# A change to a kernel

A Trainium2 kernel in raw Bass. Each change is traced through the code before it is run; then its result is given, and at the end why.

## The inputs

From the reference program:

~~~python
kernel_name = 'mk_seq_preln_d1_jaxref_r8_549cf1'
_drawn_inputs = setup_inputs
def setup_inputs(seed: int=0):
    np.random.seed(seed)
    _w = jnp.asarray
    def _L0_attn_setup():
        import jax, jax.numpy as jnp
        import numpy as np
        EPS = 1e-05
        HEADS = 16
        DIM_HEAD = 64
        SCALE = DIM_HEAD ** (-0.5)
        def _layernorm(x, g, b):
            mu = jnp.mean(x, axis=-1, keepdims=True)
            var = jnp.var(x, axis=-1, keepdims=True)
            return (x - mu) * jax.lax.rsqrt(var + EPS) * g + b
        key = jax.random.key(seed)
        ks = jax.random.split(key, 4)
        b, n, dim = (2, 256, 128)
        inner = HEADS * DIM_HEAD
        x = jax.random.normal(ks[0], (b, n, dim), dtype=jnp.float32)
        Wq = jax.random.normal(ks[1], (dim, inner), dtype=jnp.float32) * dim ** (-0.5)
        Wkv = jax.random.normal(ks[2], (dim, 2 * DIM_HEAD), dtype=jnp.float32) * dim ** (-0.5)
        Wo = jax.random.normal(ks[3], (inner, dim), dtype=jnp.float32) * inner ** (-0.5)
        return {'x': x, 'ln1_g': jnp.ones((dim,), jnp.float32), 'ln1_b': jnp.zeros((dim,), jnp.float32), 'Wq': Wq, 'Wkv': Wkv, 'Wo': Wo, 'ln2_g': jnp.ones((dim,), jnp.float32), 'ln2_b': jnp.zeros((dim,), jnp.float32)}
    _L0_attn_in = _L0_attn_setup()
    def _L0_ffn_setup():
        import jax, jax.numpy as jnp
        import numpy as np
        H = 128
        F = 512
        E = 8
        TOP_K = 2
        B, S = (1, 256)
        key = jax.random.key(seed)
        k0, k1, k2, k3 = jax.random.split(key, 4)
        hidden_states = jax.random.normal(k0, (B, S, H), dtype=jnp.float32)
        gate_w = jax.random.normal(k1, (E, H), dtype=jnp.float32) * 0.02
        gate_up_w = jax.random.normal(k2, (E, 2 * F, H), dtype=jnp.float32) * 0.02
        down_w = jax.random.normal(k3, (E, H, F), dtype=jnp.float32) * 0.02
        return {'hidden_states': hidden_states, 'gate_w': gate_w, 'gate_up_w': gate_up_w, 'down_w': down_w}
    _L0_ffn_in = _L0_ffn_setup()
    _d = {'L0_attn_x': _L0_attn_in['x'], 'L0_attn_ln1_g': _L0_attn_in['ln1_g'], 'L0_attn_ln1_b': _L0_attn_in['ln1_b'], 'L0_attn_Wq': _L0_attn_in['Wq'], 'L0_attn_Wkv': _L0_attn_in['Wkv'], 'L0_attn_Wo': _L0_attn_in['Wo'], 'L0_attn_ln2_g': _L0_attn_in['ln2_g'], 'L0_attn_ln2_b': _L0_attn_in['ln2_b'], 'L0_ffn_gate_w': _L0_ffn_in['gate_w'], 'L0_ffn_gate_up_w': _L0_ffn_in['gate_up_w'], 'L0_ffn_down_w': _L0_ffn_in['down_w']}
    _x0 = _d['L0_attn_x']
    _d['L0_attn_x'] = jax.random.normal(jax.random.fold_in(jax.random.key(seed), 1), (4, 512, 128), dtype=_x0.dtype)
    del _x0
    return _d
def setup_inputs(seed=0):
    import zlib
    import numpy as np
    out = dict(_drawn_inputs(seed))
    spreads = {'L0_attn_ln1_g': (1.0, 0.2),
     'L0_attn_ln1_b': (0.0, 0.1),
     'L0_attn_ln2_g': (1.0, 0.2),
     'L0_attn_ln2_b': (0.0, 0.1)}
    factors = {'L0_ffn_gate_w': 8.0, 'L0_ffn_gate_up_w': 8.0, 'L0_ffn_down_w': 8.0}
    for name, (base, spread) in spreads.items():
        noise = np.random.default_rng([zlib.crc32(name.encode()), seed]).standard_normal(out[name].shape)
        drawn = base * np.exp(spread * noise) if base else spread * noise
        out[name] = jnp.asarray(drawn.astype(out[name].dtype))
    for name, factor in factors.items():
        out[name] = (out[name] * factor).astype(out[name].dtype)
    return out
~~~

## The kernel

This version passes the check below. Parts that the changes do not touch are left out, as marked.

~~~python
from contextlib import ExitStack
import concourse.bass as bass
from concourse import mybir
F32 = mybir.dt.float32
F32R = mybir.dt.float32r
U32 = mybir.dt.uint32
ALU = mybir.AluOpType
ACT = mybir.ActivationFunctionType
AX_X = mybir.AxisListType.X
P = 128
HEADS = 16
DH = 64
EPS = 1e-5
UH = 8
UP = UH // 2
JT = 4
TOP_K = 2
Q_SLOTS = 10
SUM_SLOTS = 6
RAW_SLOTS = 5
SPREAD = 32
LOW_ROW = 32
# ... lines 23 to 25 left out
    def place(slot, order, kind, u, a):
        placed.append((slot, order, (kind, u, a)))
# ... lines 28 to 50 left out
    for n, (head, _) in enumerate(shifts(units)):
        place(FIRST_SHIFT_AT[n] if n < 2 else JT * head - lead + 1, 3, "SHIFT", n, 0)
    for u in range(units):
        after = slots * (u + 1)
# ... lines 55 to 68 left out
MAX_LEAD = 6
IN_STEPS = ("STAT0", "APPLY0", "XT", "XL", "K", "KL", "V", "VC")
IN_AT = (5, 14, 18, 18, 21, 22, 25, 26)
AFTER_AT = (29, 30, 33, 43, 51, 52, 54, 54, 55, 57, 58, 60, 63, 67, 69, 82, 84, 86, 88)
LATE_AFTER_AT = (29, 30, 33, 41, 45, 47, 48, 48, 49, 50, 52, 53, 54, 55, 56, 58, 59, 60, 61)
PV_AT = (6, 8, 9, 11)
NORM_AT = (14, 17, 19, 22)
OUT_LAG = 5
RECIP_STEPS = ("SUMS", "SPREAD", "RECIP", "GATHER")
RECIP_AT = (6, 6, 9, 9)
SUM_AT = (-7, 5)
LAST_SUM_AT = (-7, 4)
LAST_STEPS = (("SUMS", 0), ("SPREAD", 0), ("RECIP", 0), ("GATHER", 0), ("NORM", 0), ("NORM", 1), ("OUT", 0),
              ("NORM", 2), ("OUT", 1), ("NORM", 3), ("OUT", 2), ("OUT", 3))
FIRST_Q_AT = (-3, 3)
FIRST_SHIFT_AT = (-7.5, 2)
FIRST_V_AT = 5
LATER = 8
VECTOR_HEADS = (7,)
WQ_PAIRS = (0, 1, 2, 4, 8)
BUSY = {"start": 20, "K": 8, "MAX": 5, "V": 3, "rows": 1}
def shifts(units):
    return [(0, 2), (2, 2)] + [(head, 4) for head in range(4, units * UH, 4)]
EXPERTS = 8
SLOT = P
ROW = P + 2
NOWHERE = 1 << 20
LIST_TILES = (9, 8)
FIRST_TILES = sum(LIST_TILES)
RAW_TILES = 6
EARLY_ROWS = 2
OPEN = 3
EARLY_SENDS = 0
AFTER_STEPS = ("YT", "YSTAT", "YADD", "XSTAT", "XNORM", "X3T", "LOGIT", "CHOOSE0", "CHOOSE1", "CHOOSE2",
               "CHOOSE3", "CHOOSE4", "CHOOSE5", "RANK", "PLACE", "LIST0", "LIST1", "LIST2", "LIST3")
def kernel_body(nc, x, ln1_g, ln1_b, wq, wkv, wo, ln2_g, ln2_b, gate_wT, gate_upT, downT,
                              eye, head_rows, sum_rows, low_parts, lower, out):
    NB, S, D = x.shape
    T = NB * S
    TPB = S // P
    E = gate_wT.shape[1]
    F = gate_upT.shape[2] // 2
    FC = F // P
    UNITS = NB * HEADS // UH
    PAIRS = HEADS // 2
    SCALE = float(DH) ** -0.5
# ... lines 115 to 117 left out
    sorted_rows = nc.dram_tensor("sorted_rows", [(E + 1) * T, ROW], F32).ap()
    parts = nc.dram_tensor("parts", [TOP_K * T, P], F32).ap()
    NT = (TOP_K * T + E * (SLOT - 1)) // SLOT
    REST = NT - FIRST_TILES
    JS = T // SLOT
    for count, batches in ((LIST_TILES[0], NB - 2), (FIRST_TILES, NB - 1)):
        assert count * SLOT < TOP_K * batches * S - E * (SLOT - 1) + SLOT
    LB = NB - 1
    FILLS = (E + 1) * T // S
# ... lines 127 to 130 left out
    with ExitStack() as whole:
        def sb(stack, name, shape, dt=F32):
            return stack.enter_context(nc.sbuf_tensor(name, shape, dt))
        def ps(stack, name, shape):
            return stack.enter_context(nc.psum_tensor(name, shape, F32))
        def sem(name):
            return whole.enter_context(nc.semaphore(name))
# ... lines 138 to 152 left out
        before = sb(whole, "before", [P, P])
# ... lines 154 to 237 left out
        def tile_in(k):
            return k if k < FIRST_TILES else FIRST_TILES + (k - FIRST_TILES) // 2
        def tiles_with(k):
            return sum(tile_in(n) == tile_in(k) for n in range(NT))
        count = {"dve": 0, "pool": 0, "ln": 0, "ln_pool": 0, "ln_dve": 0}
        def link(dve, ins):
            ins.then_inc(dve_own, 1)
            count["dve"] += 1
            dve.wait_ge(dve_own, count["dve"])
        def link_pool(pool, ins):
            ins.then_inc(pool_own, 1)
            count["pool"] += 1
            pool.wait_ge(pool_own, count["pool"])
# ... lines 251 to 253 left out
        def ln_moments(dve, tile):
            if count["ln_dve"]:
                dve.wait_ge(ln_rstd, count["ln_dve"])
            count["ln_dve"] += 1
            for t in range(TPB):
                last = nc.vector.bn_stats(stats[:, t, :], tile[:, t, :])
            link(dve, last)
            for t in range(TPB):
                last = nc.vector.bn_aggr(moments[:, t, :], stats[:, t, :])
            last.then_inc(ln_stats, 1)
        def ln_rsqrt(pool, twice=False):
            scale, add = (1.0 + EPS, EPS * EPS) if twice else (1.0, EPS)
            count["ln_pool"] += 1
            pool.wait_ge(ln_stats, count["ln_pool"])
            if count["ln_pool"] >= 2:
                pool.wait_ge(*applied[count["ln_pool"] - 2])
            nc.gpsimd.tensor_scalar(neg_mean[:, :], moments[:, :, 0], -1.0, 1.0, ALU.mult, ALU.mult)
            link_pool(pool, nc.gpsimd.tensor_scalar(var_eps[:, :], moments[:, :, 1], scale, add, ALU.mult, ALU.add))
            link_pool(pool, nc.gpsimd.tensor_tensor(rstd[:, :], var_eps[:, :], minus_half[:, :], ALU.pow))
            nc.gpsimd.tensor_tensor(offset[:, :], neg_mean[:, :], rstd[:, :], ALU.mult).then_inc(ln_rstd, 1)
        def ln_apply(act, dst, src, tiles=range(TPB)):
            count["ln"] += 1
            act.wait_ge(ln_rstd, count["ln"])
            for t in tiles:
                last = nc.scalar.activation(dst[:, t, :], src[:, t, :], ACT.Identity, bias=offset[:, t:t + 1],
                                            scale=rstd[:, t:t + 1])
            return last
        def after_bank_read(kind, b):
            return {"YT": (z_ready, b + 1), "X3T": (x3T_ready, b + 1), "LOGIT": (logit_less, b + 1),
                    "RANK": (rank_read, b + 1)}[kind]
# ... lines 284 to 337 left out
        def add_offset(pool, b):
            tiles = x1[:, b * TPB:(b + 1) * TPB, :]
            pool.wait_ge(xn_ready, b + 2)
            pool.wait_ge(consts2_in, 64)
            nc.gpsimd.tensor_tensor(tiles, tiles, b2[:, :].unsqueeze(1).broadcast_to([P, TPB, P]),
                                    ALU.add).then_inc(x1_offset, 1)
# ... lines 344 to 366 left out
        def send_rows(i):
            n, t = divmod(i, TPB)
            nc.gpsimd.indirect_dma_start(
                out=sorted_rows, out_offset=bass.IndirectOffsetOnAxis(ap=place_i[:, n, t:t + 1], axis=0),
                in_=xr[:, n, t, :], in_offset=None, bounds_check=E * T - 1,
                oob_is_err=False).then_inc(rows_sent, 16)
        def last_norms(dve, kind, tiles, bank):
            def moments_of(tile):
                for t in range(TPB):
                    last = nc.vector.bn_stats(stats[:, t, :], tile[:, t, :])
                link(dve, last)
                for t in range(TPB):
                    last = nc.vector.bn_aggr(moments[:, t, :], stats[:, t, :])
                link(dve, last)
                nc.vector.tensor_scalar(var_eps[:, :], moments[:, :, 1], EPS, None, ALU.add).then_inc(ln_stats, 1)
                count["ln_dve"] += 1
                link(dve, nc.vector.tensor_scalar(neg_mean[:, :], moments[:, :, 0], -1.0, None, ALU.mult))
# ... lines 384 to 533 left out
        def load_expert(pe, k):
            tile_expert.append(pe.value_load(tile_at[0:1, 0, k:k + 1], min_val=0, max_val=E - 1))
        def load_gate_up(sp, e):
            sp.dma_start(raw_w[:, e * 2 * F:(e + 1) * 2 * F], gate_upT[e]).then_inc(w_in[e], 16)
        def load_rows(sp, k, dst):
            at = sp.value_load(tile_at[0:1, 1, k:k + 1], min_val=0, max_val=(E + 1) * T - SLOT)
            sp.dma_start(dst, sorted_rows[bass.ds(at, SLOT), :]).then_inc(xs_in[tile_in(k)], 16)
# ... lines 541 to 550 left out
        def vector_sums(head):
            return head // UH == last_unit and head % UH in VECTOR_HEADS
        gpsimd_heads = [h for h in range(UNITS * UH) if not vector_sums(h)]
        vector_heads = [h for h in range(UNITS * UH) if vector_sums(h)]
        vec_sum = sem("vec_sum")
        def sums_done(eng, heads):
            eng.wait_ge(head_sum, sum(h < heads for h in gpsimd_heads))
            if any(h < heads for h in vector_heads):
                eng.wait_ge(vec_sum, sum(h < heads for h in vector_heads))
        def tail_vector(dve, kind, u, a):
            if kind == "RECIP":
# ... lines 562 to 568 left out
            if kind == "NORM":
# ... lines 570 to 574 left out
                nc.vector.tensor_tensor(ao[:, k % 2, :], sum_ps[:, :], raw[:, k % RAW_SLOTS, :],
                                        ALU.mult).then_inc(ao_ready, 1)
        def tail_sync(sp, kind, u):
            if kind == "SPREAD":
# ... lines 579 to 584 left out
            if kind == "GATHER":
# ... lines 586 to 588 left out
                else:
                    sp.wait_ge(consts_set, 1)
                for part in range(2):
                    sp.dma_start(rhl[part * LOW_ROW:part * LOW_ROW + UH, :].bitcast(F32),
                                 halves[:, part, :].bitcast(F32)).then_inc(rhl_in, 16)
        def tail_scalar(act, kind, u, a):
            if kind == "SUMS":
# ... lines 596 to 599 left out
            if kind == "RAW":
# ... lines 601 to 604 left out
                nc.scalar.activation(raw[:, k % RAW_SLOTS, :], pv_ps[:, :], ACT.Copy).then_inc(raw_ready, 1)
            if kind == "OUT" and (u * UP + a) % PAIRS == PAIRS - 1:
                b = (u * UP + a) // PAIRS
                act.wait_ge(out_mm, PAIRS * (b + 1))
# ... lines 609 to 613 left out
        def tail_tensor(pe, kind, u, a):
            b = u // 2
            if kind == "SUM":
                k = 2 * u + a
                sums_done(pe, 4 * (k + 1))
                if a == 0 and u >= 1:
                    pe.wait_ge(ao_ready, u * UP)
                for i in range(4):
                    last = nc.tensor.matmul(sum_ps[32 * i:32 * i + 32, :],
                                            sumsel[:, a, :],
                                            psums[:, (4 * k + i) % SUM_SLOTS, :],
                                            start=(a == 0), stop=(a == 1), skip_group_check=True)
                last.then_inc(sum_mm, 1)
            if kind == "NORM":
                k = u * UP + a
                pe.wait_ge(rhl_in, 32 * (u + 1))
                if k >= 1:
                    pe.wait_ge(ao_ready, k)
                nc.tensor.matmul(sum_ps[:, :], headsel[:, a, :], rhl[:, :], start=True,
                                 stop=True).then_inc(norm_mm, 1)
            if kind == "OUT":
                k = u * UP + a
                c = k % PAIRS
                pe.wait_ge(ao_ready, k + 1)
                if k == 0:
                    pe.wait_ge(wo_in, 16)
                if c == 0 and b >= 1:
                    pe.wait_ge(y_ready, b)
                nc.tensor.matmul(y_ps[:, :], wof[:, c, :], ao[:, k % 2, :], start=c == 0,
                                 stop=c == PAIRS - 1).then_inc(out_mm, 1)
        last_pv = max(n for n, step in enumerate(steps) if step[0] == "PV")
        tail_steps = [step for step in steps[last_pv:] if step[0] in ("RAW", *RECIP_STEPS, "NORM", "OUT")]
        assert all(step in tail_steps or step[0] in ("PV", "SUM") for step in steps[last_pv:])
        steps = [step for step in steps if step not in tail_steps]
        with ExitStack() as att:
            q_hl = sb(att, "q_hl", [P, Q_SLOTS, S], F32R)
            q_hm = sb(att, "q_hm", [P, Q_SLOTS, S], F32R)
            xh = sb(att, "xh", [P, 2, S], F32R)
            xl = sb(att, "xl", [P, 2, S], F32R)
            wqh = sb(att, "wqh", [P, HEADS * DH], F32R)
            wql = sb(att, "wql", [P, HEADS * DH], F32R)
            gcol = sb(att, "gcol", [P, 1])
            bcol = sb(att, "bcol", [P, 1])
            xn = x3
            xnT = z[:, :, :].rearrange("p t d -> p (t d)")
            khh = sb(att, "khh", [P, 2, S], F32R)
            kly = sb(att, "kly", [P, 2, S], F32R)
            v = sb(att, "v", [P, 2, TPB, DH])
            wkh = sb(att, "wkh", [P, P], F32R)
            wkl = sb(att, "wkl", [P, P], F32R)
            wvh = sb(att, "wvh", [P, DH], F32R)
            wvl = sb(att, "wvl", [P, DH], F32R)
            rowmax = sb(att, "rowmax", [P, 2, 4 * JT])
            less_max = sb(att, "less_max", [P, 2, 32], F32R)
            mrow = sb(att, "mrow", [32, 2, P], F32R)
            prob = sb(att, "prob", [P, 4, JT, S])
            fold = sb(att, "fold", [P, 2, S])
            blank = raw_w[:, 0:TPB * ROW].rearrange("p (t c) -> p t c", c=ROW)
            idle_rows = q_hm[:, Q_SLOTS - 1, :]
            wq_raw = prob[:, 0, 0:2, :].rearrange("p a s -> p (a s)")
            wk_raw = prob[:, 1, 0, 0:P]
            wv_raw = prob[:, 1, 0, P:P + DH]
            hs_raw = raw[:, RAW_SLOTS - 1, :].rearrange("p (u n) -> p u n", n=P)
            max_ps = ps(att, "max_ps", [P, 2, S])
            s_ps = ps(att, "s_ps", [P, 2, S])
            blank_set = sem("blank_set")
            mrow_in = [sem(f"mrow_in{n}") for n in range(2)]
            def rows_came(eng, n):
                eng.wait_ge(mrow_in[n % 2], 16 * sum(heads // 2 for _, heads in shift_heads[n % 2:n + 1:2]))
            def k_bank(b):
                return pv_ps if b == 0 else q_ps
            block = att.enter_context(nc.Block())
            @block.sync
            def _(sp):
                sp.dma_start(x1[:, 0:TPB, :], x_t[0]).then_inc(x1_in[0], 16)
                for dst, src in ((ident[:, :], eye), (gcol[:, :], ln1_g.rearrange("(p o) -> p o", o=1)),
                                 (bcol[:, :], ln1_b.rearrange("(p o) -> p o", o=1)),
                                 (sumsel[:, :, :], sum_rows)):
                    sp.dma_start(dst, src).then_inc(consts_in, 16)
                sp.dma_start(wk_raw[:, 0:DH], wkv[:, 0:DH]).then_inc(wkv_in, 16)
                sp.dma_start(wk_raw[:, DH:P], wkv[:, 0:DH]).then_inc(wkv_in, 16)
                sp.dma_start(wv_raw, wkv[:, DH:2 * DH]).then_inc(wkv_in, 16)
                sp.dma_start(wq_raw, wq).then_inc(wq_in, 16)
                sp.dma_start(wof[:, :, :], wo.rearrange("(c p) n -> p c n", p=P)).then_inc(wo_in, 16)
                for half in range(2):
                    for part in range(2):
                        row = part * LOW_ROW + half * UH // 2
                        sp.dma_start(hs_raw[row:row + UH // 2, :, :],
                                     head_rows[half + 2 * part:P:32, :, :]).then_inc(hs_in, 16)
                for b in range(1, NB):
                    sp.dma_start(x1[:, b * TPB:(b + 1) * TPB, :], x_t[b]).then_inc(x1_in[b], 16)
                for dst, src in ((g2[:, :], ln2_g.partition_broadcast(P)), (b2[:, :], ln2_b.partition_broadcast(P)),
                                 (gw[:, :], gate_wT), (tri[:, :, :], lower)):
                    sp.dma_start(dst, src).then_inc(consts2_in, 16)
                for kind, u, a in steps:
                    tail_sync(sp, kind, u)
                    if kind == "SHIFT":
                        head, heads = shift_heads[u]
                        sp.wait_ge(mrow_ready, u + 1)
                        if head >= Q_SLOTS:
                            sp.wait_ge(score_mm, (head + heads - Q_SLOTS) * JT)
                        for h in range(0, heads, 2):
                            slot = (head + h) % Q_SLOTS
                            first = (head % 4 + h) * JT
# ... lines 718 to 721 left out
                        for n in range(4 * u, min(4 * u + 4, FILLS)):
                            sp.dma_start(sorted_rows[n * S:(n + 1) * S, :].rearrange("(p r) c -> p r c", r=TPB),
                                         blank[:, :, :]).then_inc(rows_filled, 16)
                    if kind == "V" and u == NB - 1:
                        sp.wait_ge(rows_filled, 16 * FILLS)
                        for e in range(E):
# ... lines 728 to 733 left out
            def _(pool):
# ... lines 735 to 737 left out
                def split(raw_ap, high, low, done):
                    link_pool(pool, nc.gpsimd.tensor_scalar(high, raw_ap, 1.0, 1.0, ALU.mult, ALU.mult))
                    nc.gpsimd.tensor_tensor(low, raw_ap, high.bitcast(F32), ALU.subtract).then_inc(done, 1)
                def set_constants(pool):
# ... lines 742 to 748 left out
                    nc.gpsimd.iota(bases[:, :], pattern=[[T, E]], base=0, channel_multiplier=0,
                                   allow_small_or_imprecise_dtypes=True)
                    nc.gpsimd.iota(steps_of[:, :, :], pattern=[[0, E], [SLOT, JS]], base=0,
                                   channel_multiplier=0, allow_small_or_imprecise_dtypes=True)
                    nc.gpsimd.memset(begun[:, :], 0.0)
                    nc.gpsimd.iota(places[:, :], pattern=[[1, REST]], base=0, channel_multiplier=0,
                                   allow_small_or_imprecise_dtypes=True).then_inc(consts_set, 1)
                for kind, u, a in steps:
                    if kind == "STAT0":
                        ln_rsqrt(pool, twice=True)
                    if kind == "STAT0" and u == 0:
                        pool.wait_ge(wkv_in, 48)
                        split(wk_raw, wkh[:, :], wkl[:, :], wkv_split)
                        split(wv_raw, wvh[:, :], wvl[:, :], wkv_split)
                        pool.wait_ge(wq_in, 16)
                        for first, end in zip(WQ_PAIRS, WQ_PAIRS[1:]):
                            part = slice(first * P, end * P)
                            split(wq_raw[:, part], wqh[:, part], wql[:, part], wq_split)
                    if kind == "Q":
                        k = u * UP + a
                        pool.wait_ge(q_hi, 2 * (k + 1))
                        slots = slice(2 * k % Q_SLOTS, 2 * k % Q_SLOTS + 2)
                        nc.gpsimd.tensor_scalar(q_hm[0:DH, slots, :], q_hl[0:DH, slots, :].bitcast(F32),
                                                1.0, 1.0, ALU.mult, ALU.mult).then_inc(q_top, 1)
                        if k == 0:
                            link_pool(pool, nc.gpsimd.memset(headsel[:, :, :].bitcast(F32), 0.0))
                            link_pool(pool, nc.gpsimd.memset(rhl[:, :].bitcast(F32), 0.0))
                            pool.wait_ge(hs_in, 64)
                            for part in range(2):
                                held = slice(part * LOW_ROW, part * LOW_ROW + UH)
                                nc.gpsimd.tensor_scalar(headsel[held, :, :], hs_raw[held, :, :], 1.0, 1.0, ALU.mult,
                                                        ALU.mult).then_inc(headsel_set, 1)
                                pool.wait_ge(headsel_set, part + 1)
                            set_constants(pool)
                    if kind == "EXP" and a % JT == JT - 1:
                        head = u * UH + a // JT
                        if not vector_sums(head):
# ... lines 786 to 794 left out
                            nc.gpsimd.tensor_tensor(psums[:, head % SUM_SLOTS, :], fold[:, 0, :], fold[:, 1, :],
                                                    ALU.add).then_inc(head_sum, 1)
                    if kind == "XL" and u >= 1:
                        pool.wait_ge(xh_ready, u + 1)
                        nc.gpsimd.tensor_tensor(xl[:, u % 2, :], xnT[:, :], xh[:, u % 2, :].bitcast(F32),
                                                ALU.subtract).then_inc(xl_ready, 1)
                    if (kind, u) == ("YT", 0) or (kind == "VC" and u >= 1):
                        add_offset(pool, u)
                    if kind in AFTER_STEPS:
# ... lines 804 to 807 left out
            def _(dve):
                nc.vector.memset(kly[DH:DH + 1, :, :].bitcast(F32), 1.0).then_inc(ones_set, 1)
                link(dve, nc.vector.memset(less_max[:, :, :].bitcast(F32), 0.0))
                for kind, u, a in steps:
                    b = u
                    if kind == "STAT0":
                        dve.wait_ge(x1_in[b], 16)
                        ln_moments(dve, x1[:, b * TPB:(b + 1) * TPB, :])
                    if (kind, u) == ("APPLY0", 0):
                        dve.wait_ge(ln_rstd, 1)
                        for t in range(TPB // 2, TPB):
                            last = nc.vector.tensor_scalar(xn[:, t, :], x1[:, t, :], neg_mean[:, t:t + 1],
                                                           rstd[:, t:t + 1], ALU.add, ALU.mult)
                        last.then_inc(xn_ready, 1)
                    if kind == "XT":
                        dve.wait_ge(x_turned, b + 1)
                        if b == 0:
                            dve.wait_ge(consts_in, 64)
                        else:
                            dve.wait_ge(xh_ready, b)
                            dve.wait_ge(xl_ready, b)
                        nc.vector.tensor_scalar(xnT[:, :], q_ps[:, :], gcol[:, :], bcol[:, :], ALU.mult,
                                                ALU.add).then_inc(xnT_sb, 1)
                    if kind == "XL" and b == 0:
                        dve.wait_ge(xh_ready, 1)
                        nc.vector.tensor_tensor(xl[:, 0, :], xnT[:, :], xh[:, 0, :].bitcast(F32),
                                                ALU.subtract).then_inc(xl_ready, 1)
                    if kind == "KL":
                        dve.wait_ge(kh_ready, b + 1)
                        nc.vector.tensor_tensor(kly[0:DH, b % 2, :], k_bank(b)[0:DH, :],
                                                khh[0:DH, b % 2, :].bitcast(F32),
                                                ALU.subtract).then_inc(kl_ready, 1)
                    if kind == "QLO":
                        for hd in range(2):
                            h = 2 * (u * UP + a) + hd
                            dve.wait_ge(q_hi, h + 1)
                            nc.vector.tensor_tensor(q_hl[DH:P, h % Q_SLOTS, :], q_ps[DH * hd:DH * hd + DH, :],
                                                    q_hl[0:DH, h % Q_SLOTS, :].bitcast(F32),
                                                    ALU.subtract).then_inc(q_lo, 1)
                    if kind == "MAX":
                        k = u * UH * JT + a
                        head, it = divmod(k, JT)
                        group, i = divmod(head, 4)
                        dve.wait_ge(max_mm, k + 1)
                        col = i * JT + it
                        if i == 0 and it == 0 and group >= 2:
                            dve.wait_ge(mrow_ready, group)
                        nc.vector.tensor_reduce(rowmax[:, group % 2, col:col + 1], max_ps[:, k % 2, :], AX_X,
                                                ALU.max).then_inc(max_done, 1)
                    if kind == "SHIFT":
                        head, heads = shift_heads[u]
                        group, i = divmod(head, 4)
                        cols = slice(i * JT, (i + heads) * JT)
                        dve.wait_ge(max_done, (head + heads) * JT)
                        if u >= 2:
                            rows_came(dve, u - 2)
                        link(dve, nc.vector.tensor_scalar(less_max[:, u % 2, cols], rowmax[:, group % 2, cols], -1.0, None,
                                                          ALU.mult))
                        for n in range(P // 32):
                            part = slice(32 * n, 32 * n + 32)
                            last = nc.vector.transpose(mrow[:, u % 2, part].bitcast(F32),
                                                       less_max[part, u % 2, :].bitcast(F32))
                        last.then_inc(mrow_ready, 1)
                    if kind == "EXP" and a % JT >= 1 and vector_sums(u * UH + a // JT):
                        head, jt = u * UH + a // JT, a % JT
                        total = psums[:, head % SUM_SLOTS, :]
                        if jt == 1:
                            dve.wait_ge(sum_mm, (head - SUM_SLOTS) // 4 + 1)
                        dve.wait_ge(exp_done, head * JT + jt + 1)
                        added = nc.vector.tensor_tensor(total, prob[:, head % 4, 0, :] if jt == 1 else total,
                                                        prob[:, head % 4, jt, :], ALU.add)
                        if jt < JT - 1:
                            link(dve, added)
                        else:
                            added.then_inc(vec_sum, 1)
                    tail_vector(dve, kind, u, a)
                    if kind in AFTER_STEPS:
                        after_vector(dve, kind, b, q_ps)
            @block.scalar
            def _(act):
                for kind, u, a in steps:
                    b = u
                    if kind == "APPLY0":
                        if b >= 1:
                            act.wait_ge(x_turned, b)
                        ln_apply(act, xn, x1[:, b * TPB:(b + 1) * TPB, :],
                                 range(TPB // 2 if b == 0 else TPB)).then_inc(xn_ready, 1)
                    if kind == "XT":
                        act.wait_ge(xnT_sb, b + 1)
                        if b >= 2:
                            act.wait_ge(q_mm, (b - 1) * PAIRS)
                        nc.scalar.activation(xh[:, b % 2, :], xnT[:, :], ACT.Copy).then_inc(xh_ready, 1)
                    if kind == "K":
                        act.wait_ge(k_mm, b + 1)
                        nc.scalar.activation(khh[:, b % 2, :], k_bank(b)[:, :], ACT.Copy).then_inc(kh_ready, 1)
                    if kind == "VC":
                        act.wait_ge(v_mm, b + 1)
                        nc.scalar.activation(v[:, b % 2, :, :], q_ps[:, 0:TPB * DH].rearrange("p (t d) -> p t d", d=DH),
                                             ACT.Copy).then_inc(v_ready, 1)
                    if kind == "QHI":
                        k = u * UP + a
                        act.wait_ge(q_mm, k + 1)
                        if 2 * k >= Q_SLOTS:
                            act.wait_ge(score_mm, (2 * k + 2 - Q_SLOTS) * JT)
# ... lines 912 to 914 left out
                    if kind == "EXP":
                        k = u * UH * JT + a
                        head, jt = divmod(k, JT)
                        act.wait_ge(score_mm, k + 1)
                        if k == 0:
                            act.wait_ge(wkv_split, 2)
                            act.wait_ge(wq_split, len(WQ_PAIRS) - 1)
                            act.wait_ge(headsel_set, 2)
                        elif head >= 4 and jt == 0:
                            act.wait_ge(pv_mm, (head - 4) // 2 + 1)
                            if vector_sums(head - 4):
# ... lines 926 to 934 left out
            def _(pe):
                def product(dst, wh, wl, mh, ml, start, stop):
                    nc.tensor.matmul(dst, wh, mh, start=start, stop=False, skip_group_check=True)
                    nc.tensor.matmul(dst, wl, mh, start=False, stop=False, skip_group_check=True)
                    return nc.tensor.matmul(dst, wh, ml, start=False, stop=stop, skip_group_check=True)
                def bank_read(kind, u, a):
                    if kind in AFTER_STEPS:
                        return after_bank_read(kind, u)
                    return {"XT": (xnT_sb, u + 1), "K": (kl_ready, u + 1), "V": (v_ready, u + 1),
                            "Q": (q_lo, 2 * (u * UP + a + 1))}[kind]
                def keep_busy(times):
                    for _ in range(times):
                        nc.tensor.matmul(y_ps[:, :], idle_rows[:, 0:P], idle_rows, start=True, stop=True)
                pe.wait_ge(idle_set, 1)
                keep_busy(BUSY["start"])
                pe.wait_ge(consts_in, 64)
                in_bank = None
                for kind, u, a in steps:
                    b = u // 2
                    if u == 0 and a == 0 and kind in BUSY:
                        keep_busy(BUSY[kind])
                    if kind in ("XT", "K", "V", "Q", "YT", "X3T", "LOGIT", "RANK") and (kind, u) != ("K", 0):
                        if in_bank:
                            pe.wait_ge(*bank_read(*in_bank))
# ... lines 959 to 964 left out
                    if kind == "K":
# ... lines 966 to 968 left out
                        product(k_bank(u)[:, :], wkh[:, :], wkl[:, :], xh[:, u % 2, :], xl[:, u % 2, :],
                                True, True).then_inc(k_mm, 1)
                    if kind == "V":
                        for t in range(TPB):
                            tile = slice(t * P, (t + 1) * P)
                            last = product(q_ps[:, t * DH:(t + 1) * DH], xh[:, u % 2, tile], xl[:, u % 2, tile],
                                           wvh[:, :], wvl[:, :], t == 0, t == TPB - 1)
                        last.then_inc(v_mm, 1)
                    if kind == "Q":
                        c = (u * UP + a) % PAIRS
                        if u * UP + a in WQ_PAIRS[:-1]:
                            pe.wait_ge(wq_split, WQ_PAIRS.index(c) + 1)
                        if u == 0 and a == 0:
                            pe.wait_ge(xl_ready, 1)
                        wcols = slice(c * P, (c + 1) * P)
                        product(q_ps[:, :], wqh[:, wcols], wql[:, wcols], xh[:, b % 2, :], xl[:, b % 2, :],
                                True, True).then_inc(q_mm, 1)
                    if kind == "MAX":
                        i, it = divmod(a, JT)
# ... lines 988 to 992 left out
                        if k >= 2:
                            pe.wait_ge(max_done, k - 1)
                        nc.tensor.matmul(max_ps[:, k % 2, :], q_hl[:, k // JT % Q_SLOTS, it * P:(it + 1) * P],
                                         khh[:, b % 2, :], start=True, stop=True).then_inc(max_mm, 1)
                    if kind == "EXP":
                        k = u * UH * JT + a
# ... lines 999 to 1014 left out
                        nc.tensor.matmul(s_ps[:, k % 2, :], kly[0:DH + 1, b % 2, keys],
                                         q_hm[0:DH + 1, slot, :],
                                         start=False, stop=True).then_inc(score_mm, 1)
                    if kind == "PV":
                        pair, jt = divmod(a, JT)
# ... lines 1020 to 1039 left out
        with ExitStack() as moe:
            GU, DN = 2 * F, FC * P
# ... lines 1042 to 1044 left out
            EOW = 16
# ... lines 1046 to 1062 left out
            def rows(k):
                if k < EARLY_ROWS:
                    return xs_early[:, k, :]
                return xs_first[:, k - EARLY_ROWS, :] if k < FIRST_TILES else xs_rest[:, k - FIRST_TILES, :]
# ... lines 1067 to 1072 left out
            BETWEEN = {"YT": 3, "YSTAT": 3, "YADD": 4, "XSTAT": 4, "XNORM": 5, "X3T": 6, "LOGIT": 6, "CHOOSE0": 6, "CHOOSE1": 7,
                       "CHOOSE2": 7, "CHOOSE3": 8, "CHOOSE4": 8, "RANK": 9, "CHOOSE5": 9, "PLACE": 9, "LIST0": 10, "LIST1": 11,
                       "LIST2": 11, "LIST3": 12}
            SEND_AT = 9
            ROW_SENDS = range(SEND_AT, SEND_AT + TOP_K * TPB * 2 // 3 + 1)
            assert SEND_AT >= BETWEEN["PLACE"] and EOW >= TOP_K * TPB + 4
            BEHIND = ("LOGIT",)
            def between(k):
                return [kind for kind in AFTER_STEPS if BETWEEN[kind] == k]
            def results_due(k):
                due = 0
                for turn in range(3, k + 1):
                    step = 1
                    if turn in ROW_SENDS:
                        step = 0
                    elif turn >= ROW_SENDS.stop:
                        step = 1 + (turn - ROW_SENDS.stop) % 2
                    due = min(due + step, turn - 2, NT)
                return due
            VECTOR_LOW = 3
            def low_gate_up(eng, e, done):
                eng.wait_ge(wh_ready, e + 1)
                cols = slice(e * GU, (e + 1) * GU)
                eng.tensor_tensor(wl[:, cols], raw_w[:, cols], wh[:, cols].bitcast(F32), ALU.subtract).then_inc(done, 1)
            def low_gate_up_pieces(pool, e):
                pool.wait_ge(wh_ready, e + 1)
                for n in range(2):
                    cols = slice(e * GU + n * F, e * GU + (n + 1) * F)
                    nc.gpsimd.tensor_tensor(wl[:, cols], raw_w[:, cols], wh[:, cols].bitcast(F32),
                                            ALU.subtract).then_inc(wl_pool, 1)
                    pool.wait_ge(wl_pool, 2 * (e - VECTOR_LOW) + n + 1)
            def sent(eng, k):
                eng.wait_ge(parts_sent[k % EOW], 16 * (k // EOW + 1))
# ... lines 1106 to 1108 left out
                def load_down(e):
                    sp.dma_start(wd[:, e * DN:(e + 1) * DN].rearrange("p (c n) -> p c n", n=P),
                                 downT[e].rearrange("(c p) n -> p c n", p=P)).then_inc(wd_in, 16)
# ... lines 1112 to 1137 left out
                def send(k):
                    pool.wait_ge(eow_ready, k + 1)
                    nc.gpsimd.indirect_dma_start(
                        out=parts, out_offset=bass.IndirectOffsetOnAxis(ap=rows(k)[:, P + 1:P + 2].bitcast(U32), axis=0),
                        in_=eow[:, k % EOW, :], in_offset=None, bounds_check=TOP_K * T - 1,
                        oob_is_err=False).then_inc(parts_sent[k % EOW], 16)
# ... lines 1144 to 1158 left out
            def _(dve):
                def x_low(k):
                    dve.wait_ge(xeh_ready, k + 1)
                    if k >= 2:
                        dve.wait_ge(up_mm, k - 1)
                    nc.vector.tensor_tensor(xel[:, k % 2, :], xt_ps[:, :], xeh[:, k % 2, :].bitcast(F32),
                                            ALU.subtract).then_inc(xel_ready, 1)
                def hidden(k):
                    dve.wait_ge(gelu_done, k + 1)
                    dve.wait_ge(up_mm, k + 1)
                    if k >= 2:
                        dve.wait_ge(ht_mm, k - 1)
                    nc.vector.tensor_tensor(ha[:, k % 2, :], up_ps[:, k % 2, :], gl[:, k % 2, :],
                                            ALU.mult).then_inc(ha_ready, 1)
                def weigh(k):
                    dve.wait_ge(down_mm, k + 1)
                    if k >= EOW:
                        sent(dve, k - EOW)
                    nc.vector.tensor_scalar(eow[:, k % EOW, :], down_ps[:, :], rows(k)[:, P:P + 1], None,
                                            ALU.mult).then_inc(eow_ready, 1)
                tail_vector(dve, "RECIP", last_unit, 0)
                low_gate_up(dve, 0, wl_ready)
# ... lines 1181 to 1204 left out
                def high_weights(e):
                    gate_up = slice(e * GU, (e + 1) * GU)
                    act.wait_ge(w_in[e], 16)
                    nc.scalar.activation(wh[:, gate_up], raw_w[:, gate_up], ACT.Copy).then_inc(wh_ready, 1)
                def x_high(k):
                    act.wait_ge(xt_mm, k + 1)
                    if k >= 2:
                        act.wait_ge(up_mm, k - 1)
                    nc.scalar.activation((xe if k < RAW_TILES else xeh)[:, k % 2, :], xt_ps[:, :],
                                         ACT.Copy).then_inc(xeh_ready, 1)
                def gelu(k):
                    act.wait_ge(gate_mm, k + 1)
                    if k >= 2:
                        act.wait_ge(ha_ready, k - 1)
                    nc.scalar.activation(gl[:, k % 2, :], gate_ps[:, k % 2, :], ACT.Gelu).then_inc(gelu_done, 1)
                def take_turned(k):
                    act.wait_ge(ht_mm, k + 1)
                    if k >= 2:
                        act.wait_ge(down_mm, k - 1)
                    nc.scalar.activation(ht[:, k % 2, :], ht_ps[:, :], ACT.Copy).then_inc(ht_ready, 1)
# ... lines 1225 to 1255 left out
                def turn_in(k):
                    if k == 0:
                        pe.wait_ge(raw_ready, UNITS * UP)
                    elif k <= RAW_TILES:
                        pe.wait_ge(xeh_ready, k)
                    else:
                        pe.wait_ge(xel_ready, k - RAW_TILES)
                    pe.wait_ge(xs_in[tile_in(k)], 16 * tiles_with(k))
                    nc.tensor.transpose(xt_ps[:, :], rows(k)[:, 0:P], ident[:, :]).then_inc(xt_mm, 1)
                def weights(k, of_each, first, width):
                    return bass.ds(tile_expert[k] * of_each + first, width)
                def times(dst, k, first):
                    cols = weights(k, GU, first, F)
                    if k < RAW_TILES:
                        return nc.tensor.matmul(dst, xe[:, k % 2, :], raw_w[:, cols], start=True, stop=True)
                    nc.tensor.matmul(dst, xeh[:, k % 2, :], wh[:, cols], start=True, stop=False)
                    nc.tensor.matmul(dst, xeh[:, k % 2, :], wl[:, cols], start=False, stop=False)
                    return nc.tensor.matmul(dst, xel[:, k % 2, :], wh[:, cols], start=False, stop=True)
                def turn_hidden(k):
                    pe.wait_ge(ha_ready, k + 1)
                    if k >= 1:
                        pe.wait_ge(ht_ready, k)
                    for c in range(FC):
                        part = slice(c * P, (c + 1) * P)
                        last = nc.tensor.transpose(ht_ps[:, part], ha[:, k % 2, part], ident[:, :])
                    last.then_inc(ht_mm, 1)
                def down(k):
                    pe.wait_ge(ht_ready, k + 1)
                    if k >= 1:
                        pe.wait_ge(eow_ready, k)
                    else:
                        pe.wait_ge(ao_ready, UNITS * UP)
                    for c in range(FC):
                        last = nc.tensor.matmul(down_ps[:, :], ht[:, k % 2, c * P:(c + 1) * P],
                                                wd[:, weights(k, DN, c * P, P)], start=c == 0, stop=c == FC - 1)
                    last.then_inc(down_mm, 1)
                def between_step(kind):
                    if kind in ("X3T", "LOGIT", "RANK"):
                        pe.wait_ge(*after_bank_read({"X3T": "YT", "LOGIT": "X3T", "RANK": "LOGIT"}[kind], LB))
                    after_tensor(pe, kind, LB, bank)
                def gate(k):
                    if k < RAW_TILES:
                        pe.wait_ge(xeh_ready, k + 1)
                    else:
                        pe.wait_ge(xel_ready, k + 1 - RAW_TILES)
                    if k >= 2:
                        pe.wait_ge(gelu_done, k - 1)
                    times(gate_ps[:, k % 2, :], k, 0).then_inc(gate_mm, 1)
                def up(k):
                    if k >= 2:
                        pe.wait_ge(ha_ready, k - 1)
                    times(up_ps[:, k % 2, :], k, F).then_inc(up_mm, 1)
                def keep_busy(times):
                    for _ in range(times):
                        nc.tensor.matmul(ht_ps[:, :], headsel[:, 0, :], headsel[:, :, :].rearrange("p k c -> p (k c)"),
                                         start=True, stop=True)
# ... lines 1312 to 1363 left out
        for part in range(2):
# ... lines 1365 to 1375 left out
def kernel(**inputs):
# ... lines 1377 to 1380 left out
    def plain(name):
        return _np.ascontiguousarray(inputs[name])
    def turned(name, *axes):
        return _np.ascontiguousarray(_np.transpose(_np.asarray(inputs[name]), axes))
# ... lines 1385 to 1393 left out
    for name, a in data.items():
        arrays[f"in_{name}"] = a
        args.append(nc.dram_tensor(f"in_{name}", a.shape, _mybir.dt.from_np(a.dtype), kind="ExternalInput").ap())
    out = nc.dram_tensor("out_0", data["x"].shape, F32, kind="ExternalOutput").ap()
# ... lines 1398 to 1401 left out
~~~

## The check

Each version is built for the chip and then run in the instruction-level simulator with its race detector on. The run must end, and the outputs must be finite and agree with the reference within bounds. A version can fail by a data race, a semaphore race, a deadlock, NaN or inf, wrong values, a read of memory that it has not written, or a refusal by the build. The simulator fills memory that was never written with NaN and refuses most reads of bytes that still belong to an earlier tile.

## Change 1, to the kernel above

~~~diff
--- before.py
+++ after.py
@@ -663,7 +663,6 @@
             wkl = sb(att, "wkl", [P, P], F32R)
             wvh = sb(att, "wvh", [P, DH], F32R)
             wvl = sb(att, "wvl", [P, DH], F32R)
-            rowmax = sb(att, "rowmax", [P, 2, 4 * JT])
             less_max = sb(att, "less_max", [P, 2, 32], F32R)
             mrow = sb(att, "mrow", [32, 2, P], F32R)
             prob = sb(att, "prob", [P, 4, JT, S])
@@ -852,21 +851,18 @@
                         col = i * JT + it
                         if i == 0 and it == 0 and group >= 2:
                             dve.wait_ge(mrow_ready, group)
-                        nc.vector.tensor_reduce(rowmax[:, group % 2, col:col + 1], max_ps[:, k % 2, :], AX_X,
-                                                ALU.max).then_inc(max_done, 1)
+                        nc.vector.tensor_reduce(less_max[:, group % 2, col:col + 1], max_ps[:, k % 2, :], AX_X,
+                                                ALU.max, negate=True).then_inc(max_done, 1)
                     if kind == "SHIFT":
                         head, heads = shift_heads[u]
-                        group, i = divmod(head, 4)
-                        cols = slice(i * JT, (i + heads) * JT)
+                        group = head // 4
                         dve.wait_ge(max_done, (head + heads) * JT)
                         if u >= 2:
                             rows_came(dve, u - 2)
-                        link(dve, nc.vector.tensor_scalar(less_max[:, u % 2, cols], rowmax[:, group % 2, cols], -1.0, None,
-                                                          ALU.mult))
                         for n in range(P // 32):
                             part = slice(32 * n, 32 * n + 32)
                             last = nc.vector.transpose(mrow[:, u % 2, part].bitcast(F32),
-                                                       less_max[part, u % 2, :].bitcast(F32))
+                                                       less_max[part, group % 2, :].bitcast(F32))
                         last.then_inc(mrow_ready, 1)
                     if kind == "EXP" and a % JT >= 1 and vector_sums(u * UH + a // JT):
                         head, jt = u * UH + a // JT, a % JT
~~~

### Trace

1. The hunks, in order.
- Hunk 1 drops the SBUF tensor `rowmax` [P, 2, 16].
- Hunk 2a makes the MAX reduce write `less_max[:, group % 2, col]` with `negate=True`, still incrementing `max_done`.
- Hunk 2b makes SHIFT compute only `group = head // 4`. The linked `tensor_scalar` into `less_max[:, u % 2, cols]` goes. The four transposes read `less_max[part, group % 2, :]` and still write `mrow[:, u % 2, part]`.

2. Names and space. The printed uses of `rowmax` were the reduce and the removed multiply. `i` and `cols` in SHIFT were used only by the multiply. SBUF shrinks by 128 bytes per partition.

3. Legality of the reduce. It reads one PSUM tensor, `max_ps[:, k % 2, :]`, and writes a [P, 1] column of 4-byte F32R in SBUF. The removed multiply also wrote `less_max` as F32R, so rounding on output happens once, as before. The operation is a maximum, so no sum is accumulated in a narrow type. With the result negated, the column holds -max, as the multiply by -1.0 gave.

4. Indices. `shifts` gives (0,2), (2,2), (4,4), (8,4), and so on.
- SHIFT 0: group 0, read slot 0, `mrow` slot 0, live columns 0..7.
- SHIFT 1: group 0, read slot 0, `mrow` slot 1, live columns 8..15. MAX k=8 has head 2, i=2, it=0, col 8, slot 0. These agree.
- SHIFT 2: heads 4..7, group 1, read slot 1, `mrow` slot 0.
- SHIFT 3: group 2, read slot 0, `mrow` slot 1.
- The last is SHIFT 16, head 60, group 15, read slot 1, `mrow` slot 0.
The sync side takes `first = (head % 4 + h) * JT`: row 0 for SHIFT 0 and row 8 for SHIFT 1. Rows and columns match. The DMA lines themselves are left out.

5. Are all 32 columns initialised before a transpose? `link(dve, nc.vector.memset(less_max...))` zeroes both slots and waits. SHIFT 0 may see zeros in columns 8..15, which are finite and outside its rows. Columns 16..31 stay zero.

6. Does the removed link leave a read-after-write? The Trainium skill's VectorE page says the DRAIN does not make this safe on one engine. The transposes follow `dve.wait_ge(max_done, (head + heads) * JT)`: 8 for SHIFT 0, 16 for SHIFT 1, 32 for SHIFT 2. That counts exactly the reduces through the group's live columns, so the live values have landed.

7. A transpose reads the whole row, however. Could a reduce beyond the count be in flight in the same slot? For SHIFT 2 onward all 16 columns are counted, and the next group writes the other slot. For SHIFT 1 the count 16 completes group 0. Only SHIFT 0 is exposed, to MAX k=8..15 if any is issued before it. The MAX placement is in left-out schedule lines. SHIFT 0 sits at -7.5 and `FIRST_Q_AT` is (-3, 3). Heads 0 and 1 must have their Q before SHIFT 0, so those two positions appear to belong to later pairs, putting heads 2 and 3 after SHIFT 0. This is likely but not proved by printed lines.

8. Slot reuse. MAX of group 2 (k=32) writes slot 0, last read by SHIFT 1; `dve.wait_ge(mrow_ready, group)` requires 2, which is SHIFT 1's completion. Group 3 requires 3, SHIFT 2, the reader of slot 1. Group 15 requires 15, SHIFT 14, which reads group 13. The existing wait fits the new buffer exactly.

9. Group 0 has no such wait between SHIFT 0's reads and MAX k=8's write to column 8. Both are on VectorE, whose queue is strict FIFO, and the later operation starts after the pipe empties. The hazard is write-after-read, and column 8 is not among the rows SHIFT 0 sends. If Q of heads 2 and 3 does come after SHIFT 0, QLO on VectorE increments `q_lo` after the transposes, the tensor side needs that Q for its matmul, and `dve.wait_ge(max_mm, k + 1)` at 9 carries the order back. The matmul's own wait is in left-out lines.

10. `mrow` reuse. SHIFT 2 waits `rows_came(dve, 0)` before writing slot 0, and that wait remains ahead of the transposes. Increment counts of `max_done` and `mrow_ready` are unchanged. The removed link drops one `dve_own` increment together with its wait, and `count["dve"]` follows, so no wait is left short.

11. PSUM release. `max_done` still fires on the reduce that reads `max_ps`, so the matmul's `max_done, k - 1` wait protects the same bank.

12. Weighing. Values, slots and counts agree. The riskiest access is SHIFT 0's full-width read of `less_max` slot 0 beside MAX k=8; its live columns are closed by the `max_done` wait at 8, and the rest depends on the early order, which appears to place MAX 8 later. The forecast is a pass, with a data race as the remaining risk.

Verdict before the run: it passes the check (chance of passing: 73 in 100).

### Result

The version failed with a data race.

~~~text
RaceCondition: Single-core race (core 0)
WRITE(less_max) without proper synchronization with prior op READ(less_max) which is DVE instruction #28, but this WRITE is only synchronized with DVE instructions through #26.
Prior Instruction I-971 : DVE StreamTranspose wait:S[max_done]>=8 out=[dt.float32@mrow_set:[[256, 32], [1, 32]]] in=[dt.float32@less_max_set:[[64, 32], [1, 32]]] 
Current Instruction I-976 : DVE TensorReduce wait:S[max_mm]>=9 out=[dt.float32r@less_max_set+8:[[64, 128], [1, 1]]] in=[dt.float32@max_ps_set:[[1024, 128], [1, 512]]] op=AluOpType.max axis=AxisListType.X negate=True  update:S[max_done]++1
~~~

## Trying a fix

The current instruction, I-976, waits for `max_mm` at 9 and writes `less_max` at offset 8: it is MAX k=8, head 2, slot 0, column 8. The prior one, I-971, is DVE instruction #28, a SHIFT 0 transpose (`max_done` at 8) that reads the full 32 columns of that slot. The write is ordered only through #26, so the order by way of `q_lo` that step 9 supposed does not cover the transpose. The change moved the reduce's output from `rowmax` into this transposed buffer. The printed `mrow_ready` wait covers only groups from 2 on, while group 0 is split between two shifts. A repair has to make MAX 8 wait for SHIFT 0's last transpose. The reduce's branch is the place, since MAX 9 to 15 follow it. Groups 1 to 15 have one shift each and need no such wait.

~~~diff
--- before.py
+++ after.py
@@ -852,4 +852,6 @@
                         if i == 0 and it == 0 and group >= 2:
                             dve.wait_ge(mrow_ready, group)
+                        if head == 2 and it == 0:
+                            dve.wait_ge(mrow_ready, 1)
                         nc.vector.tensor_reduce(less_max[:, group % 2, col:col + 1], max_ps[:, k % 2, :], AX_X,
                                                 ALU.max, negate=True).then_inc(max_done, 1)
~~~

SHIFT 0 precedes MAX 8 in the vector program, as the message shows, so its increment of `mrow_ready` to 1 needs nothing behind the new wait, and no deadlock follows. SHIFT 1's increment is ordered after the wait. Later slot reuse has the waits for `group`. No count or space changes. The remaining risk is another access that relied on the removed link's `dve_own` wait, hidden so far; that weighs less than the closed fault. Chance of passing: 86 in 100.

The patched version passed the check.

The run confirms that `dve.wait_ge(mrow_ready, 1)` closes the reported pair and that no second fault was hidden, including behind the removed link; the patched version was not run on a chip. The patch cures the fault. It orders MAX 8 after SHIFT 0's transposes, and the whole change stays. The same wait right after SHIFT 0's `last.then_inc(mrow_ready, 1)` would also serve.

## Why change 1 failed

The rule behind the message is that, between two VectorE compute instructions with no explicit drain between, a later write needs a wait chain covering the earlier read; queue order does not count.

In the passing kernel MAX wrote `rowmax`. Only SHIFT's linked multiply read it, for SHIFT 0 in columns 0..7, and after the initial memset `less_max` was written only inside SHIFT, one slot per parity of `u`.

On a chip harm is unlikely, and it was not run. Column 8 becomes row 8 of `mrow` slot 0, while SHIFT 0's two heads have live rows 0..7 by `cols` and `first` (the DMA lines are left out). The VectorE queue is FIFO by the Trainium skill, and no live value depends on this pair.

The trace in hindsight. Step 9 found the exact pair and closed it wrongly. It leaned first on "strict FIFO" and the emptied pipe, which this checker does not accept as an order; the Trainium skill's VectorE page also says that a next operation which is not held starts before the pipe empties. It leaned then on "If Q of heads 2 and 3 does come after SHIFT 0", a condition that was never shown, and the message refutes the resulting order.

Step 7 called SHIFT 0 exposed only to a MAX issued before it. A MAX issued after it is the write-after-read that failed. Step 8 said the wait "fits the new buffer exactly"; that holds between groups, but not inside group 0, which `shifts` splits into (0, 2) and (2, 2).

The printed split, the full-row read and the condition on the reuse wait showed that no direct wait guarded the pair. Step 12 did name it as the riskiest access, but let a presumed schedule close it. The patched version supplies that direct wait and passed.

To carry over. When a change merges a staging buffer into one that is read by whole rows, check each whole-row read against every later write to any column of that row, and require a wait, or a chain of waits, that covers the reader's completion, also where both are on one engine (there an explicit drain between them serves too); FIFO order and unused columns do not satisfy this race detector.
